# Reworking the tail of the FFN: spike counting and output of the last four tiles, shared between VectorE, GpSimd and two PSUM banks

A Trainium2 kernel in raw Bass, reviewed for correctness before it was run.

## The reference

~~~python
import numpy as np
import jax
import jax.numpy as jnp
def _softmax(x, axis=-1):
    return jax.nn.softmax(x, axis=axis)
def _gelu(x):
    return jax.nn.gelu(x, approximate=True)
def _silu(x):
    return jax.nn.silu(x)
def _sigmoid(x):
    return jax.nn.sigmoid(x)
def _layernorm(x, axis=-1, eps=1e-05):
    m = jnp.mean(x, axis=axis, keepdims=True)
    v = jnp.var(x, axis=axis, keepdims=True)
    return (x - m) / jnp.sqrt(v + eps)
def _scatter_add(tgt, idx, src, axis=0):
    return tgt.at[idx].add(src)
def _segment_sum(src, seg, n):
    return jax.ops.segment_sum(src, seg, n)
kernel_name = 'mk_seq_preln_d1_jaxref_r4_2c2511'
def setup_inputs(seed: int=0):
    np.random.seed(seed)
    _w = jnp.asarray
    def _L0_attn_setup():
        import jax, jax.numpy as jnp
        import numpy as np
        B, N, D = (4, 1024, 256)
        H, DH = (16, 64)
        EPS = 1e-06
        key = jax.random.key(seed)
        ks = jax.random.split(key, 6)
        s = 1.0 / np.sqrt(D)
        return {'x': jax.random.normal(ks[0], (B, N, D), dtype=jnp.float32), 'Wq': jax.random.normal(ks[1], (D, H * DH), dtype=jnp.float32) * s, 'Wk': jax.random.normal(ks[2], (D, H * DH), dtype=jnp.float32) * s, 'Wv': jax.random.normal(ks[3], (D, H * DH), dtype=jnp.float32) * s, 'Wo': jax.random.normal(ks[4], (H * DH, D), dtype=jnp.float32) * s, 'bo': jnp.zeros((D,), dtype=jnp.float32)}
    _L0_attn_in = _L0_attn_setup()
    def _L0_ffn_setup():
        import jax, jax.numpy as jnp
        import numpy as np
        import math
        BETA = 0.9
        THRESHOLD = 1.0
        NUM_STEPS = 5
        ALPHA = 2.0
        @jax.custom_vjp
        def spike_fn(u):
            return (u > 0).astype(u.dtype)
        def _spike_fwd(u):
            return (spike_fn(u), u)
        def _spike_bwd(u, g):
            s = jnp.pi / 2.0 * ALPHA * u
            return (g * (ALPHA / 2.0) / (1.0 + s * s),)
        spike_fn.defvjp(_spike_fwd, _spike_bwd)
        key = jax.random.key(seed)
        k1, k2, k3 = jax.random.split(key, 3)
        n_embd = 256
        x = jax.random.normal(k1, (4, 512, n_embd), dtype=jnp.float32)
        W_fc = jax.random.normal(k2, (4 * n_embd, n_embd), dtype=jnp.float32) / math.sqrt(n_embd)
        W_proj = jax.random.normal(k3, (n_embd, 4 * n_embd), dtype=jnp.float32) / math.sqrt(4 * n_embd)
        return {'x': x, 'W_fc': W_fc, 'W_proj': W_proj}
    _L0_ffn_in = _L0_ffn_setup()
    _d = {'L0_attn_x': _L0_attn_in['x'], 'L0_attn_Wq': _L0_attn_in['Wq'], 'L0_attn_Wk': _L0_attn_in['Wk'], 'L0_attn_Wv': _L0_attn_in['Wv'], 'L0_attn_Wo': _L0_attn_in['Wo'], 'L0_attn_bo': _L0_attn_in['bo'], 'L0_ffn_W_fc': _L0_ffn_in['W_fc'], 'L0_ffn_W_proj': _L0_ffn_in['W_proj']}
    _x0 = _d['L0_attn_x']
    _d['L0_attn_x'] = jax.random.normal(jax.random.fold_in(jax.random.key(seed), 1), (4, 2048, 256), dtype=_x0.dtype)
    del _x0
    return _d
def reference(L0_attn_x, L0_attn_Wq, L0_attn_Wk, L0_attn_Wv, L0_attn_Wo, L0_attn_bo, L0_ffn_W_fc, L0_ffn_W_proj):
    def _L0_attn_ref(x, Wq, Wk, Wv, Wo, bo):
        import jax, jax.numpy as jnp
        import numpy as np
        B, N, D = (4, 1024, 256)
        H, DH = (16, 64)
        EPS = 1e-06
        def split_heads(t):
            b, n, _ = t.shape
            return t.reshape(b, n, H, DH).transpose(0, 2, 1, 3)
        q = split_heads(x @ Wq)
        k = split_heads(x @ Wk)
        v = split_heads(x @ Wv)
        q = jax.nn.elu(q) + 1.0
        k = jax.nn.elu(k) + 1.0
        k_sum = k.sum(axis=2)
        z = jnp.einsum('bhnd,bhd->bhn', q, k_sum)[..., None] + EPS
        kv = jnp.einsum('bhnd,bhne->bhde', k, v)
        out = jnp.einsum('bhnd,bhde->bhne', q, kv) / z
        out = out.transpose(0, 2, 1, 3).reshape(x.shape[0], x.shape[1], H * DH)
        return out @ Wo + bo
    def _L0_ffn_ref(x, W_fc, W_proj):
        import jax, jax.numpy as jnp
        import numpy as np
        import math
        BETA = 0.9
        THRESHOLD = 1.0
        NUM_STEPS = 5
        ALPHA = 2.0
        @jax.custom_vjp
        def spike_fn(u):
            return (u > 0).astype(u.dtype)
        def _spike_fwd(u):
            return (spike_fn(u), u)
        def _spike_bwd(u, g):
            s = jnp.pi / 2.0 * ALPHA * u
            return (g * (ALPHA / 2.0) / (1.0 + s * s),)
        spike_fn.defvjp(_spike_fwd, _spike_bwd)
        h = jnp.square(jax.nn.relu(jnp.einsum('bsd,fd->bsf', x, W_fc)))
        y = jnp.einsum('bsf,df->bsd', h, W_proj)
        def step(mem, _):
            reset = jax.lax.stop_gradient(spike_fn(mem - THRESHOLD))
            mem_new = BETA * mem + y - reset * THRESHOLD
            spk = spike_fn(mem_new - THRESHOLD)
            return (mem_new, spk)
        mem0 = jnp.zeros_like(y)
        _, spks = jax.lax.scan(step, mem0, None, length=NUM_STEPS)
        return jnp.sum(spks, axis=0) / NUM_STEPS
    x = L0_attn_x
    x = x + _L0_attn_ref(_layernorm(x, axis=-1), L0_attn_Wq, L0_attn_Wk, L0_attn_Wv, L0_attn_Wo, L0_attn_bo)
    x = x + _L0_ffn_ref(_layernorm(x, axis=-1), L0_ffn_W_fc, L0_ffn_W_proj)
    return x
_drawn_inputs = setup_inputs
def setup_inputs(seed=0):
    import zlib
    import numpy as np
    out = dict(_drawn_inputs(seed))
    spreads = {'L0_attn_bo': (0.0, 0.1)}
    factors = {'L0_attn_Wq': 3.478}
    for name, (base, spread) in spreads.items():
        noise = np.random.default_rng([zlib.crc32(name.encode()), seed]).standard_normal(out[name].shape)
        drawn = base * np.exp(spread * noise) if base else spread * noise
        out[name] = jnp.asarray(drawn.astype(out[name].dtype))
    for name, factor in factors.items():
        out[name] = (out[name] * factor).astype(out[name].dtype)
    return out
~~~

## The kernel before

This version passed the check below.

Parts that the change does not touch are left out, as marked.

~~~python
from contextlib import ExitStack
import concourse.bass as bass
import numpy as np
from concourse import mybir
ACT = mybir.ActivationFunctionType
ALU = mybir.AluOpType
AX = mybir.AxisListType
F32 = mybir.dt.float32
F16 = mybir.dt.float16
P = 128
HI, LO = 0, 1
PRODUCTS = ((HI, HI), (HI, LO), (LO, HI))
LN_EPS = 1e-5
EXP_LN_SET = 6
Z_EPS = 1e-6
QK_SCALE = 16.0
FC_SCALE = 16.0
PROJ_SCALE = 256.0
QN_SCALE = 256.0
M_SCALE = 64.0
def spike_thresholds(beta=0.9, threshold=1.0, steps=5):
    f = np.float32
# ... lines 23 to 43 left out
def build(nc, x_in, Wq_in, Wk_in, Wv_in, Wo_in, bo_in, Wfc_in, Wproj_in, out):
    B, N, D = x_in.shape
    HD = Wq_in.shape[1]
    F = Wfc_in.shape[0]
    DH = 64
    H = HD // DH
    C2 = D // P
    PAIRS = HD // P
    FB = F // P
    TILES = B * N // P
    BT = TILES // B
    CHUNKS = TILES // 4
    HALF = 512
    assert (D, HD, F, N) == (256, 1024, 1024, 2048)
    THRESHOLDS = spike_thresholds()
    x_rows = x_in.rearrange("b n d -> (b n) d")
    out_rows = out.rearrange("b n d -> (b n) d")
    xT_spill = nc.dram_tensor("xT_spill", [TILES * P, 2 * D], F16).ap()
    ks_rows = nc.dram_tensor("ks_rows", [B, HD], F32).ap()
    ctx = ExitStack()
    with ctx:
        def sb(name, shape, dt):
            return ctx.enter_context(nc.sbuf_tensor(name, shape, dt))
        def sem(name):
            return ctx.enter_context(nc.semaphore(name))
        def sems(name, n):
            return [sem(f"{name}{i}") for i in range(n)]
        wq = sb("wq", [P, 2, C2, HD], F16)
# ... lines 72 to 120 left out
        proj = ctx.enter_context(nc.psum_tensor("proj", [P, 2, HD], F32))
        acc = ctx.enter_context(nc.psum_tensor("acc", [P, 4, HALF], F32))
# ... lines 123 to 142 left out
        chain_free = sem("chain_free")
        m_hi = sem("m_hi")
        xT_loaded = sems("xT_loaded", 4)
        xT_early_loaded = sem("xT_early_loaded")
        xb_loaded = sems("xb_loaded", 4)
        q_proj, q_neg, q_exp, q_elu = sem("q_proj"), sem("q_neg"), sem("q_exp"), sem("q_elu")
        q_ks, q_z, q_zeps, q_rz = sem("q_ks"), sem("q_z"), sem("q_zeps"), sem("q_rz")
        q_norm, q_hi, q_lo = sem("q_norm"), sem("q_hi"), sem("q_lo")
        qT_ready = sems("qT_ready", 4)
        o_done, x_biased, x2_done = sem("o_done"), sem("x_biased"), sem("x2_done")
        x2_half = sem("x2_half")
        xn2T_ready = sems("xn2T_ready", 4)
        f1_done, h_relu, h_sq, h_hi, h_lo = (sem(n) for n in ("f1_done", "h_relu", "h_sq", "h_hi", "h_lo"))
        f2_done = sem("f2_done")
        spike_steps = sem("spike_steps")
        out_ready = sem("out_ready")
        out_stored = sems("out_stored", 4)
        last_stored = sem("last_stored")
        class LayerNorm:
            def __init__(self, name):
                self.bn, self.stats = sem(name + "_bn"), sem(name + "_stats")
                self.log, self.seed = sem(name + "_log"), sem(name + "_seed")
                self.newton = sem(name + "_newton")
                self.norm, self.hi, self.lo = sem(name + "_norm"), sem(name + "_hi"), sem(name + "_lo")
                self.centred = sem(name + "_centred")
        ln1, ln2 = LayerNorm("ln1"), LayerNorm("ln2")
        block = ctx.enter_context(nc.Block())
        def live(n):
            return 0 <= n < TILES
        def rows(n):
            return slice(n * P, (n + 1) * P)
        def x2_at(n):
            return x2[:, n % 8 * D:(n % 8 + 1) * D]
        def m_at(b, part, j):
# ... lines 177 to 181 left out
        WIDE = range(8, TILES - 8)
# ... lines 183 to 185 left out
            return n + 2
        CENTRED = 4
        def k_feat(n):
            return feat[:, n % 4, :]
        EARLY = 4
        def q_feat(n):
            if n < EARLY:
                return q_early_odd if n % 2 else q_early_even
            return feat[:, n % 4, :]
        def q_half(n, part):
            return q16_early[n % 2][:, part, :] if n < EARLY else feat16[:, n % 2, part, :]
        def qT_at(n):
            return qT_early[:, n, :, :] if n < 2 else qT[:, n % 4, :, :]
        def y_at(n):
            return acc[:, 1 - (n % 2 if n >= TILES - 6 else 0), 0:D]
        M_JOBS = 2
        def in_order(b):
            return [("kv", b, 0)] + [("m", b, i) for i in range(M_JOBS)]
        JOBS = [job for b in range(B) for job in in_order(b)]
        GUESTS = {20: ("kv", 0, 0), 22: ("m", 0, 0), 24: ("m", 0, 1), 27: ("q", 0), 33: ("q", 1),
                  36: ("kv", 1, 0), 38: ("m", 1, 0), 40: ("m", 1, 1), 44: ("q", 2), 49: ("q", 3),
                  52: ("kv", 2, 0), 54: ("m", 2, 0), 56: ("m", 2, 1)}
        Q_GUESTS = {guest[1]: n for n, guest in GUESTS.items() if guest[0] == "q"}
        def border(n):
            return n in GUESTS and n % BT == 1
        def q_guest(n, after):
            return next((tile for tile, at in Q_GUESTS.items() if at + after == n), None)
        USERS = []
        for n in range(TILES):
            if n + 1 < TILES:
                USERS.append(("k", n + 1))
            if n in GUESTS:
                USERS.append(GUESTS[n])
        LATE = {7: ("kv", B - 1, 0), 26: ("m", B - 1, 0), 29: ("m", B - 1, 1)}
# ... lines 220 to 244 left out
            return proj[:, slot("kv", b, 0), 0:HALF]
        def ks_bank(b):
            return proj[:, slot("kv", b, 0), HALF:HALF + PAIRS * 32]
        def m_half(b, i, side, qq):
            return proj[:, slot("m", b, i), side * HALF + qq * D:side * HALF + (qq + 1) * D]
        def o_bank(n):
            return acc[:, n % 2 if n < 6 else 0, 0:D]
        o_wide = acc[:, 0, :]
        o_right = acc[:, 0, D:2 * D]
        FILLED = 11
        def o_step(n):
            return n + 3
        def f1_step(n):
            return n + 7
        HALVED = TILES - 4
        def spikes_done(n):
            return 5 * (n + max(0, n - HALVED))
        def outs_done(n):
            return n + max(0, n - HALVED)
        def f2_step(n):
            return n + 9
        def at(step_of, t):
            return [n for n in range(TILES) if step_of(n) == t]
        STEPS = range(FILLED, TILES + 11)
        def blocks_of(n):
            return (2 * n, 2 * n + 1)
        def flat(w, part):
            return w[:, part, :, :].rearrange("p c n -> p (c n)")
        SPLIT = {"k": (QK_SCALE, 3, [flat(wk, part) for part in (HI, LO)]),
                 "fc": (FC_SCALE, 0, [wnat[:, 0, part, :] for part in (HI, LO)]),
                 "proj": (PROJ_SCALE, 1, [wnat[:, 1, part, :] for part in (HI, LO)]),
                 "q": (QK_SCALE, 2, [flat(wq, part) for part in (HI, LO)])}
        PIECES = [("k", i) for i in (0, 2, 1, 3)] + [(w, i) for w in ("fc", "proj", "q") for i in range(4)]
        SPLIT_AT = {n: PIECES[4 + i] for i, n in enumerate((5, 6, 7, 8, 9, 10, 11, 12, 13, 14, 15, 18))}
# ... lines 279 to 283 left out
        def _(sp):
# ... lines 285 to 304 left out
            def turn_xn(n):
                sp.wait_ge(ln1.lo, n + 1)
                wait_past(sp, k_proj, n - 3)
                wait_past(sp, xnT_spilled[n % 4], 16 * (n // 4))
# ... lines 309 to 343 left out
            LOADS = {2: ("fc", "fc"), 3: ("fc", "fc")}
# ... lines 345 to 389 left out
            def load_xT(n):
                wait_past(sp, q_proj, n - 3)
                sp.dma_start(xT[:, n % 4, :, :].rearrange("p a b -> p (a b)"), xT_spill[rows(n), :]
                             ).then_inc(xT_loaded[n % 4], 16)
            def load_x_b(n):
                wait_past(sp, x2_done, n - 3)
                load_x(n, xb_loaded)
            def turn_xn2(n):
                sp.wait_ge(ln2.lo, n + 1)
                wait_past(sp, f1_done, 4 * (n // 2 - 3))
                u = n % 2
                sp.dma_start_transpose(xn2T[:, n // 2 % 4, :, u * P:(u + 1) * P],
                                       xnat[:, n % 4, :, :].rearrange("p h d -> p (h d)")).then_inc(xn2T_ready[n % 4], 16)
            def store_out(n):
                if n == TILES - 1:
                    sp.wait_ge(out_ready, outs_done(n) + 1)
                    sp.dma_start(out_rows[rows(n), 0:P], out_t[:, n % 4, 0:P]).then_inc(out_stored[n % 4], 16)
                else:
                    sp.wait_ge(out_ready, outs_done(n + 1))
                    sp.dma_start(out_rows[rows(n), :], out_t[:, n % 4, :]).then_inc(out_stored[n % 4], 16)
            def load_first_xT(n):
                sp.wait_ge(xnT_spilled[n % 4], 16 * CHUNKS)
                sp.wait_ge(k_proj, TILES - 3 + n - EARLY)
                load_xT(n)
            load_first_xT(4)
            sp.wait_ge(ln1.norm, TILES)
            load_x_b(0)
            load_x_b(1)
            load_first_xT(5)
            load_x_b(2)
            load_x_b(3)
            load_first_xT(6)
            load_first_xT(7)
            load_xT(8)
# ... lines 424 to 463 left out
            for u in range(4):
                sp.wait_ge(out_stored[u], 16 * CHUNKS)
        @block.tensor
        def _(pe):
# ... lines 468 to 477 left out
            def first_k_tile():
                pe.wait_ge(xnT_ready[0], 16)
                for right, lefts, ready in ((HI, (HI, LO), w_hi), (LO, (HI,), w_split)):
                    for half in range(2):
# ... lines 482 to 488 left out
                        if right == LO:
                            mm.then_inc(k_proj if half else k_half_proj, 1)
            def q_tile(n):
                if n < EARLY:
# ... lines 493 to 502 left out
            def g_tile(n):
                b, first = n // BT, n % BT == 0
                pe.wait_ge(k_lo, k_done(n))
                for c2 in range(C2):
                    for half in range(2):
                        if first:
                            wait_past(pe, g_copied[c2], 2 * (b - 1) + half + 1)
                        for i, (left, right) in enumerate(PRODUCTS):
                            mm = pe.matmul(acc[:, c2 * 2 + half, :], xnat[:, n % 4, left, c2 * P:(c2 + 1) * P],
                                           feat16[:, n % 2, right, half * HALF:(half + 1) * HALF],
                                           start=(first and i == 0), stop=True, skip_group_check=True)
                mm.then_inc(g_done, 1)
            def ks_job(b):
                pe.wait_ge(k_added, BT * (b + 1))
# ... lines 517 to 521 left out
            def kv_job(b):
                for slot in range(PAIRS):
                    for c2 in range(C2):
                        for side in range(2):
                            head = 4 * (slot % 4) + 2 * side + slot // 4
                            cols = slice(head * DH, (head + 1) * DH)
                            mm = pe.matmul(kv_bank(b)[side * DH:(side + 1) * DH, slot * DH:(slot + 1) * DH],
                                           wv[:, c2, cols], gT[:, b % 2, c2, cols], start=(c2 == 0), stop=(c2 == C2 - 1))
                mm.then_inc(chain_full, 1)
            def m_job(b, i):
                pe.wait_ge(chain_free, through("kv", b, 0))
                for qq in range(2):
                    for s in range(2):
                        for side in range(2):
                            slot = 4 * s + 2 * i + qq
                            own = slice(side * DH, (side + 1) * DH)
                            mm = pe.matmul(m_half(b, i, side, qq)[s * DH:(s + 1) * DH, :],
                                           kvT[own, b % 2, slot * DH:(slot + 1) * DH], wo[own, slot, :],
                                           start=True, stop=True)
                mm.then_inc(chain_full, 1)
            def guest_job(kind, *which):
                if kind == "q":
# ... lines 544 to 561 left out
            keep_warm(13)
            pe.wait_ge(ln1.lo, 1)
            keep_warm(4)
            pe.wait_ge(w_split, 1)
# ... lines 566 to 569 left out
            keep_warm(4)
            pe.wait_ge(ln1.lo, 2)
            keep_warm(2)
            first_k_tile()
# ... lines 574 to 587 left out
            def o_tile(n):
                pe.wait_ge(qT_ready[n % 4], 32 * (n // 4 + 1))
                wait_past(pe, x2_done, n - 1 if n < 6 else n)
                if n % BT == 0:
                    pe.wait_ge(chain_free, through("m", n // BT, M_JOBS - 1))
# ... lines 593 to 599 left out
                else:
                    i = 0
                    for j in range(PAIRS):
                        for left, right in PRODUCTS:
                            i += 1
                            mm = pe.matmul(o_bank(n), qT_at(n)[:, left * PAIRS + j, :], m_at(n // BT, right, j),
                                           start=(i == 1), stop=(i == PAIRS * len(PRODUCTS)))
                mm.then_inc(o_done, 1)
            def f1_group(k):
                pair, g = k // 4, k % 4
                if g == 0:
                    for n in (2 * pair, 2 * pair + 1):
                        pe.wait_ge(xn2T_ready[n % 4], 16 * (n // 4 + 1))
                wait_past(pe, h_relu, k - 1)
                for f in (2 * g, 2 * g + 1):
                    i = 0
                    for c2 in range(C2):
                        for left, right in PRODUCTS:
                            i += 1
                            mm = pe.matmul(acc[:, 2 + g % 2, f % 2 * 2 * P:(f % 2 + 1) * 2 * P],
                                           wfcT[:, left, f * C2 + c2, :], xn2T[:, pair % 4, right * C2 + c2, :],
                                           start=(i == 1), stop=(i == C2 * len(PRODUCTS)))
                mm.then_inc(f1_done, 1)
            def f1_half(n):
                for k in blocks_of(n):
                    f1_group(k)
            def f2_tile(n):
                pair, u = n // 2, n % 2
                last = n == TILES - 2
                if u == 0:
                    pe.wait_ge(h_lo, 4 * pair + (2 if last else 4))
                if n == 0:
                    pe.wait_ge(x2_done, 6)
                if n == TILES - 5:
                    pe.wait_ge(x2_done, TILES)
                wait_past(pe, spike_steps, spikes_done(n - (n > TILES - 6)))
                i = 0
                for f in range(FB):
                    if last and f >= FB // 2 and f % 2 == 0:
                        pe.wait_ge(h_lo, 4 * pair + f // 2 + 1)
                    for left, right in PRODUCTS:
                        i += 1
                        mm = pe.matmul(y_at(n), h[:, pair % 2, left, f, u * P:(u + 1) * P], wpT[:, right, f::FB, :],
                                       start=(i == 1), stop=(i == FB * len(PRODUCTS)))
                mm.then_inc(f2_done, 1)
            pe.wait_ge(g_copied[0], 2 * B)
            o_tile(0)
            o_tile(1)
            o_tile(2)
            guest_job("kv", B - 1, 0)
            o_tile(3)
            q_tile(7)
            o_tile(4)
            for i in range(4):
                pe.wait_ge(w_turned[i], 64)
            q_tile(8)
            f1_half(0)
            q_tile(9)
            f1_half(1)
            o_tile(5)
# ... lines 660 to 679 left out
        def _(act):
# ... lines 681 to 686 left out
            def xn_hi(ln, n):
                act.wait_ge(ln.norm, n + 1)
                act.activation(xnat[:, n % 4, HI, :], xn[:, n % 2, :], ACT.Copy).then_inc(ln.hi, 1)
            def neg_part(place, dst, neg):
                act.activation(dst, place, ACT.Relu, scale=-1.0 / QK_SCALE).then_inc(neg, 1)
# ... lines 692 to 720 left out
            def centre_a(n):
                wait_past(act, ln1.lo, n - 1)
                act.activation(xn[:, n % 2, :], x_t[:, n % 4, :], ACT.Identity, bias=mv[:, n % 4, 0:1],
                               scale=-1.0).then_inc(ln1.norm, 1)
# ... lines 725 to 814 left out
            def centre(n):
                wait_past(act, ln2.lo, n - 1)
                act.activation(xn[:, n % 2, :], x2_at(n), ACT.Identity, bias=mv[:, n % 4, 0:1],
                               scale=-1.0).then_inc(ln2.centred, 1)
            def xn_hi_b(n):
                wait_past(act, xn2T_ready[n % 4], 16 * (n // 4))
                act.wait_ge(ln2.centred, n + 1)
                act.wait_ge(ln2.newton, 6 * (n // 2) + 5 + n % 2)
                act.activation(xnat[:, n % 4, HI, :], xn[:, n % 2, :], ACT.Copy,
                               scale=newt[:, n % 4, 2:3]).then_inc(ln2.hi, 1)
            def relu_block(k):
                act.wait_ge(f1_done, k + 1)
                wait_past(act, h_sq, k - 1)
                act.activation(h_r[:, k % 2, :], acc[:, 2 + k % 2, :], ACT.Relu,
                               scale=1.0 / FC_SCALE ** 2).then_inc(h_relu, 1)
            def square_block(k):
                act.wait_ge(h_relu, k + 1)
                wait_past(act, h_lo, k - 3)
                act.activation(h_f[:, k % 4, :], h_r[:, k % 2, :], ACT.Square, scale=FC_SCALE).then_inc(h_sq, 1)
            def h_hi_block(k):
                pair, g = k // 4, k % 4
                act.wait_ge(h_sq, k + 1)
                if pair == 1:
                    act.wait_ge(chain_full, through("kv", B - 1, 0))
                wait_past(act, f2_done, 2 * (pair - 1))
                act.activation(h[:, pair % 2, HI, 2 * g:2 * g + 2, :].rearrange("p f n -> p (f n)"), h_f[:, k % 4, :],
                               ACT.Copy).then_inc(h_hi, 1)
            def seed_pair(pair):
                u = 2 * pair % 4
                act.wait_ge(ln2.stats, 2 * pair + 2)
                act.activation(logv[:, u:u + 2], mv[:, u:u + 2, 1], ACT.Ln, bias=eps[:, :]).then_inc(ln2.log, 1)
                act.wait_ge(ln2.log, pair + 1)
                act.activation(seed[:, u:u + 2], logv[:, u:u + 2], ACT.Exp, scale=-0.5).then_inc(ln2.seed, 1)
                centre(2 * pair)
                centre(2 * pair + 1)
            def hi_pair(pair):
                xn_hi_b(2 * pair)
                xn_hi_b(2 * pair + 1)
# ... lines 853 to 912 left out
                        hi_pair(n // 2)
                for n in at(f1_step, t):
                    if n == TILES - 1:
                        for k in blocks_of(n):
                            relu_block(k)
                            square_block(k)
                            h_hi_block(k)
                    else:
                        relu_of(n)
                        if t == TILES:
                            q_hi_tile(t - 1)
                        h_hi_of(n)
                if live(t - 1) and t < TILES:
                    q_hi_tile(t - 1)
            n = TILES - 1
            act.wait_ge(out_ready, outs_done(n) + 2)
            act.dma_start(out_rows[rows(n), P:2 * P], out_t[:, n % 4, P:2 * P]).then_inc(last_stored, 16)
            act.wait_ge(last_stored, 16)
        @block.vector
        def _(dve):
            def ln_stats(ln, src, n):
                dve.bn_stats(bn6[:, n % 4, :], src).then_inc(ln.bn, 1)
                dve.wait_ge(ln.bn, n + 1)
                dve.bn_aggr(mv[:, n % 4, :], bn6[:, n % 4, :]).then_inc(ln.stats, 1)
            def newton(ln, n):
                u = n % 4
                r0, p, q, r1 = seed[:, u:u + 1], newt[:, u, 0:1], newt[:, u, 1:2], newt[:, u, 2:3]
                dve.wait_ge(ln.seed, n + 1)
                dve.tensor_scalar(p, mv[:, u, 1:2], LN_EPS, r0, ALU.add, ALU.mult).then_inc(ln.newton, 1)
                sign = -1.0 if n < CENTRED else 1.0
                dve.wait_ge(ln.newton, 3 * n + 1)
                dve.tensor_scalar(q, p, r0, -0.5 * sign, ALU.mult, ALU.mult).then_inc(ln.newton, 1)
                dve.wait_ge(ln.newton, 3 * n + 2)
                dve.tensor_scalar(r1, q, 1.5 * sign, r0, ALU.add, ALU.mult).then_inc(ln.newton, 1)
            def normalise(ln, src, n):
                u = n % 4
                dve.wait_ge(ln.newton, 3 * n + 3)
                dve.tensor_scalar(xn[:, n % 2, :], src, mv[:, u, 0:1], newt[:, u, 2:3],
                                  ALU.subtract, ALU.mult).then_inc(ln.norm, 1)
            def scaled_lo(ln, n):
                dve.wait_ge(ln.hi, n + 1)
                dve.scalar_tensor_tensor(out=xnat[:, n % 4, LO, :], in0=xn[:, n % 2, :], scalar=newt[:, n % 4, 2:3],
                                         in1=xnat[:, n % 4, HI, :], op0=ALU.mult, op1=ALU.subtract).then_inc(ln.lo, 1)
            def xn_lo(n):
                dve.wait_ge(ln1.hi, n + 1)
                dve.tensor_tensor(xnat[:, n % 4, LO, :], xn[:, n % 2, :], xnat[:, n % 4, HI, :],
                                  ALU.subtract).then_inc(ln1.lo, 1)
            def elu_plus_one(place, dst):
                return dve.scalar_tensor_tensor(out=dst, in0=place, scalar=QK_SCALE,
# ... lines 962 to 967 left out
            def copy_g(b):
# ... lines 969 to 971 left out
                for half in range(2):
                    dve.tensor_copy(gT[:, b % 2, 1, half * HALF:(half + 1) * HALF], acc[:, 2 + half, :]).then_inc(g_copied[1], 1)
            def take_ks(b):
                dve.wait_ge(ks_full, b + 1)
# ... lines 976 to 982 left out
                dve.wait_ge(rk_ready, b + 1)
                dve.tensor_scalar(rks[:, b, :], rk[:, b, :], M_SCALE, None, ALU.mult).then_inc(rks_ready, 1)
            def stats_a(n):
                dve.wait_ge(xa_loaded[n % 4], 16 * (n // 4 + 1))
# ... lines 987 to 1010 left out
            def m_lo_job(b, i):
                dve.wait_ge(chain_full, through("m", b, i))
                dve.wait_ge(rks_ready, b + 1)
                for side in range(2):
                    dve.wait_ge(m_hi, PAIRS * b + 4 * i + 2 * side + 2)
                    for qq in range(2):
                        j = 2 * (2 * i + qq) + side
                        lo = dve.scalar_tensor_tensor(
                            out=m_at(b, LO, j), in0=m_half(b, i, side, qq), scalar=rks[:, b, j:j + 1],
                            in1=m_at(b, HI, j), op0=ALU.mult, op1=ALU.subtract)
                lo.then_inc(chain_free, 1)
            def q_elu_tile(n):
                dve.wait_ge(q_exp, n + 1)
                elu_plus_one(q_place(n), q_feat(n)).then_inc(q_elu, 1)
            def q_times_ks(n):
                dve.wait_ge(q_elu, n + 1)
                if n % BT == 0:
                    dve.wait_ge(ks_loaded[n // BT], 16)
                dve.tensor_tensor(q_feat(n), q_feat(n), ks_at(n // BT), ALU.mult).then_inc(q_ks, 1)
            def q_reduce(n):
                dve.wait_ge(q_ks, n + 1)
                dve.tensor_reduce(zsum[:, n % 2, :], q_feat(n).rearrange("p (h d) -> p h d", h=H), AX.X, ALU.add
                                  ).then_inc(q_z, 1)
            def q_eps(n):
                dve.wait_ge(q_z, n + 1)
                dve.tensor_scalar(zeps[:, n % 2, :], zsum[:, n % 2, :], Z_EPS * QK_SCALE ** 2, 1.0 / QN_SCALE,
                                  ALU.add, ALU.mult).then_inc(q_zeps, 1)
            def q_inverse(n):
                dve.wait_ge(q_zeps, n + 1)
# ... lines 1040 to 1065 left out
            for n in range(TILES + 1):
# ... lines 1067 to 1100 left out
                if q_guest(n, 4) is not None:
                    q_reduce(q_guest(n, 4))
            def spike_step(n, k):
                y = y_at(n)
                level = THRESHOLDS[k] * PROJ_SCALE
                if k == 0:
                    dve.wait_ge(f2_done, n + 1)
                    wait_past(dve, out_ready, n)
                    dve.tensor_scalar(spikes[:, :], y, level, None, ALU.is_gt).then_inc(spike_steps, 1)
                else:
                    dve.wait_ge(spike_steps, 5 * n + k)
                    dve.scalar_tensor_tensor(out=spikes[:, :], in0=y, scalar=level, in1=spikes[:, :],
                                             op0=ALU.is_gt, op1=ALU.add).then_inc(spike_steps, 1)
            def write_out(n):
                dve.wait_ge(spike_steps, 5 * n + 5)
                wait_past(dve, out_stored[n % 4], 16 * (n // 4))
                dve.scalar_tensor_tensor(out=out_t[:, n % 4, :], in0=spikes[:, :], scalar=1.0 / len(THRESHOLDS),
                                         in1=x2_at(n), op0=ALU.mult, op1=ALU.add).then_inc(out_ready, 1)
            def halved_spikes(n):
                def cols(half):
                    return slice(half * P, (half + 1) * P)
                for k in range(5):
                    level = THRESHOLDS[k] * PROJ_SCALE
                    for half in range(2):
                        own, y = spikes[:, cols(half)], y_at(n)[:, cols(half)]
                        if k == 0:
                            dve.wait_ge(f2_done, n + 1)
                            dve.wait_ge(out_ready, outs_done(n))
                            dve.tensor_scalar(own, y, level, None, ALU.is_gt).then_inc(spike_steps, 1)
                        else:
                            dve.wait_ge(spike_steps, spikes_done(n) + 2 * k - 1 + half)
                            dve.scalar_tensor_tensor(out=own, in0=y, scalar=level, in1=own,
                                                     op0=ALU.is_gt, op1=ALU.add).then_inc(spike_steps, 1)
                wait_past(dve, out_stored[n % 4], 16 * (n // 4))
                for half in range(2):
                    dve.wait_ge(spike_steps, spikes_done(n) + 9 + half)
                    dve.scalar_tensor_tensor(out=out_t[:, n % 4, cols(half)], in0=spikes[:, cols(half)],
                                             scalar=1.0 / len(THRESHOLDS), in1=x2_at(n)[:, cols(half)],
                                             op0=ALU.mult, op1=ALU.add).then_inc(out_ready, 1)
            def residual(n):
                if n == 0:
                    for u in range(EARLY):
                        dve.wait_ge(qT_ready[u], 32)
                dve.wait_ge(o_done, n + 1)
                dve.wait_ge(x_biased, n + 1)
                so_far = x_t[:, n % 4, :]
                if n in WIDE:
                    dve.scalar_tensor_tensor(out=x2_at(n), in0=o_right, scalar=1.0 / (QN_SCALE * M_SCALE),
                                             in1=so_far, op0=ALU.mult, op1=ALU.add).then_inc(x2_half, 1)
                    dve.wait_ge(x2_half, WIDE.index(n) + 1)
                    so_far = x2_at(n)
                dve.scalar_tensor_tensor(out=x2_at(n), in0=o_bank(n), scalar=1.0 / (QN_SCALE * M_SCALE),
                                         in1=so_far, op0=ALU.mult, op1=ALU.add).then_inc(x2_done, 1)
            def stats_b(n):
                dve.wait_ge(x2_done, n + 1)
                ln_stats(ln2, x2_at(n), n)
            Q_STEPS = (q_elu_tile, q_times_ks, q_reduce, q_eps, q_inverse)
            def sum_of_q(n):
                for step in Q_STEPS[1:]:
                    step(n)
            def fresh(n):
                residual(n)
                stats_b(n)
            def newton_pair(pair):
                dve.wait_ge(ln2.seed, pair + 1)
                for stage in range(3):
                    for i in range(2):
# ... lines 1168 to 1171 left out
                        else:
                            dve.wait_ge(ln2.newton, 6 * pair + 2 * stage - 1 + i)
                            if stage == 1:
                                done = dve.tensor_scalar(q, p, r0, 0.5, ALU.mult, ALU.mult)
                            else:
                                done = dve.tensor_scalar(r1, q, -1.5, r0, ALU.add, ALU.mult)
                        done.then_inc(ln2.newton, 1)
            def lo_pair(pair):
                scaled_lo(ln2, 2 * pair)
                scaled_lo(ln2, 2 * pair + 1)
# ... lines 1182 to 1208 left out
            lo_pair(2)
            fresh(6)
            q_elu_tile(10)
            for k in range(5):
                spike_step(0, k)
            sum_of_q(10)
            write_out(0)
            fresh(7)
            for t in STEPS:
                spiking = at(f2_step, t - 1)
                if live(t) and t + 1 not in LATE:
                    q_elu_tile(t)
                for n in at(o_step, t - 1):
                    if n % 2:
                        newton_pair(n // 2)
                if t == TILES - 1:
                    for n in spiking:
                        for k in range(5):
                            spike_step(n, k)
                    sum_of_q(t)
                else:
                    for k in range(5):
                        for n in spiking:
                            if n < HALVED:
                                spike_step(n, k)
                        if live(t) and k < 4:
                            Q_STEPS[k + 1](t)
                for n in spiking:
                    if n < HALVED:
                        write_out(n)
                    else:
                        halved_spikes(n)
                for n in at(o_step, t - 1):
                    if n % 2:
                        lo_pair(n // 2)
                if t + 1 in LATE:
                    m_lo_job(*LATE[t + 1][1:])
                if t + 2 in LATE:
                    q_elu_tile(t + 1)
                for n in at(o_step, t):
                    fresh(n)
        @block.gpsimd
        def _(pool):
            def add_k(n):
                b = n // BT
                pool.wait_ge(k_elu, k_done(n))
                if n < TILES - 3:
                    pool.wait_ge(ln1.lo, n + 4)
                else:
                    pool.wait_ge(k_lo, k_done(min(n + 1, TILES - 1)))
                if n % BT == 0:
                    wait_past(pool, ks_full, b - 1)
                    pool.tensor_copy(kacc[:, b % 2, :], k_feat(n)).then_inc(k_added, 1)
                else:
                    pool.wait_ge(k_added, n)
                    pool.tensor_tensor(kacc[:, b % 2, :], kacc[:, b % 2, :], k_feat(n), ALU.add).then_inc(k_added, 1)
            def normalise_q(n, part=0, parts=1):
                own = slice(part * H // parts, (part + 1) * H // parts)
                heads = q_feat(n).rearrange("p (h d) -> p h d", h=H)[:, own, :]
                pool.wait_ge(q_rz, n + 1)
                done = pool.tensor_tensor(heads, heads,
                                          rz[:, n % 2, own].unsqueeze(2).to_broadcast([P, H // parts, DH]), ALU.mult)
                if part == parts - 1:
                    done.then_inc(q_norm, 1)
            def q_lo_tile(n, part=0, parts=1):
                own = slice(part * HD // parts, (part + 1) * HD // parts)
                pool.wait_ge(q_hi, n + 1)
                done = pool.tensor_tensor(q_half(n, LO)[:, own], q_feat(n)[:, own], q_half(n, HI)[:, own], ALU.subtract)
                if part == parts - 1:
                    done.then_inc(q_lo, 1)
            for n in range(TILES):
                add_k(n)
# ... lines 1281 to 1285 left out
            def bias_x(n):
                pool.wait_ge(xb_loaded[n % 4], 16 * (n // 4 + 1))
                pool.tensor_tensor(x_t[:, n % 4, :], x_t[:, n % 4, :], bo_all[:, :], ALU.add).then_inc(x_biased, 1)
            def h_lo_block(k):
                pair, g = k // 4, k % 4
                hi, lo = (h[:, pair % 2, part, 2 * g:2 * g + 2, :].rearrange("p f n -> p (f n)") for part in (HI, LO))
                pool.wait_ge(h_hi, k + 1)
                pool.tensor_tensor(lo, h_f[:, k % 4, :], hi, ALU.subtract).then_inc(h_lo, 1)
            def h_lo_of(n):
                for k in blocks_of(n):
                    h_lo_block(k)
            pool.wait_ge(w_loaded["bo"], 16)
            bias_x(0)
            bias_x(1)
# ... lines 1300 to 1321 left out
            q_lo_tile(9)
            h_lo_of(3)
            normalise_q(10)
            bias_x(10)
            for t in STEPS:
                if t > FILLED and live(t - 2) and t <= TILES:
                    q_lo_tile(t - 2)
                if t > FILLED and live(t - 1):
                    normalise_q(t - 1)
                if t == TILES:
                    q_lo_tile(t - 1)
                if live(t):
                    bias_x(t)
                for n in at(f1_step, t):
                    h_lo_of(n)
_INS = ['L0_attn_x', 'L0_attn_Wq', 'L0_attn_Wk', 'L0_attn_Wv', 'L0_attn_Wo', 'L0_attn_bo', 'L0_ffn_W_fc', 'L0_ffn_W_proj']
def kernel(**inputs):
    import numpy as _np
    import concourse.bacc as _bacc
    from concourse import mybir as _mybir
    from concourse.bass_utils import run_bass_kernel_spmd as _run
    nc = _bacc.Bacc("TRN2", target_bir_lowering=False, num_devices=1)
    arrays, args = {}, []
    for name in _INS:
        a = _np.ascontiguousarray(inputs[name])
        arrays[f"in_{name}_dram"] = a
        args.append(nc.dram_tensor(f"in_{name}_dram", a.shape, _mybir.dt.from_np(a.dtype), kind="ExternalInput").ap())
    shape = arrays["in_L0_attn_x_dram"].shape
    args.append(nc.dram_tensor("out_0_dram", shape, _mybir.dt.float32, kind="ExternalOutput").ap())
    build(nc, *args)
    r = _run(nc, [arrays], core_ids=[0])
    return r.results[0]["out_0_dram"]
~~~

## The change

The change shortens the end of the kernel, where the last four tiles are counted in column halves. Each half gets its own step semaphore. Tiles 60 to 62 keep their counts in separate buffers, reusing the layer-norm scratch `xn`, so that GpSimd can scale them and add the residual while VectorE goes on. For the last tile TensorE computes the two column halves into two PSUM banks with separate completions, so VectorE can start the first half while the second is still being multiplied, and each half is stored as soon as it is written.

~~~diff
--- before.py
+++ after.py
@@ -154,10 +154,13 @@
         xn2T_ready = sems("xn2T_ready", 4)
         f1_done, h_relu, h_sq, h_hi, h_lo = (sem(n) for n in ("f1_done", "h_relu", "h_sq", "h_hi", "h_lo"))
         f2_done = sem("f2_done")
         spike_steps = sem("spike_steps")
+        half_steps = sems("half_steps", 2)
+        shares = sem("shares")
         out_ready = sem("out_ready")
         out_stored = sems("out_stored", 4)
+        last_ready = sem("last_ready")
         last_stored = sem("last_stored")
         class LayerNorm:
             def __init__(self, name):
                 self.bn, self.stats = sem(name + "_bn"), sem(name + "_stats")
@@ -197,8 +200,14 @@
         def qT_at(n):
             return qT_early[:, n, :, :] if n < 2 else qT[:, n % 4, :, :]
         def y_at(n):
             return acc[:, 1 - (n % 2 if n >= TILES - 6 else 0), 0:D]
+        def last_y(half):
+            return (y_at(TILES - 1) if half == 0 else acc[:, 2, 0:D])[:, 0:P]
+        def spikes_at(n):
+            return spikes[:, :] if n < HALVED or n == HALVED + 2 else xn[:, n % 2, :]
+        def half_cols(half):
+            return slice(half * P, (half + 1) * P)
         M_JOBS = 2
         def in_order(b):
             return [("kv", b, 0)] + [("m", b, i) for i in range(M_JOBS)]
         JOBS = [job for b in range(B) for job in in_order(b)]
@@ -256,12 +265,8 @@
             return n + 3
         def f1_step(n):
             return n + 7
         HALVED = TILES - 4
-        def spikes_done(n):
-            return 5 * (n + max(0, n - HALVED))
-        def outs_done(n):
-            return n + max(0, n - HALVED)
         def f2_step(n):
             return n + 9
         def at(step_of, t):
             return [n for n in range(TILES) if step_of(n) == t]
@@ -401,12 +406,12 @@
                 sp.dma_start_transpose(xn2T[:, n // 2 % 4, :, u * P:(u + 1) * P],
                                        xnat[:, n % 4, :, :].rearrange("p h d -> p (h d)")).then_inc(xn2T_ready[n % 4], 16)
             def store_out(n):
                 if n == TILES - 1:
-                    sp.wait_ge(out_ready, outs_done(n) + 1)
+                    sp.wait_ge(last_ready, 1)
                     sp.dma_start(out_rows[rows(n), 0:P], out_t[:, n % 4, 0:P]).then_inc(out_stored[n % 4], 16)
                 else:
-                    sp.wait_ge(out_ready, outs_done(n + 1))
+                    sp.wait_ge(out_ready, n + 1)
                     sp.dma_start(out_rows[rows(n), :], out_t[:, n % 4, :]).then_inc(out_stored[n % 4], 16)
             def load_first_xT(n):
                 sp.wait_ge(xnT_spilled[n % 4], 16 * CHUNKS)
                 sp.wait_ge(k_proj, TILES - 3 + n - EARLY)
@@ -631,18 +636,28 @@
                 if n == 0:
                     pe.wait_ge(x2_done, 6)
                 if n == TILES - 5:
                     pe.wait_ge(x2_done, TILES)
-                wait_past(pe, spike_steps, spikes_done(n - (n > TILES - 6)))
-                i = 0
-                for f in range(FB):
-                    if last and f >= FB // 2 and f % 2 == 0:
-                        pe.wait_ge(h_lo, 4 * pair + f // 2 + 1)
-                    for left, right in PRODUCTS:
-                        i += 1
-                        mm = pe.matmul(y_at(n), h[:, pair % 2, left, f, u * P:(u + 1) * P], wpT[:, right, f::FB, :],
-                                       start=(i == 1), stop=(i == FB * len(PRODUCTS)))
-                mm.then_inc(f2_done, 1)
+                before = n - (n > TILES - 6)
+                wait_past(pe, spike_steps, 5 * min(before, HALVED))
+                for done in half_steps:
+                    wait_past(pe, done, 5 * (before - HALVED))
+                if n == TILES - 1:
+                    pe.wait_ge(h_relu, 4 * pair + 4)
+                for half in range(2 if n == TILES - 1 else 1):
+                    i = 0
+                    for f in range(FB):
+                        if last and f >= FB // 2 and f % 2 == 0:
+                            pe.wait_ge(h_lo, 4 * pair + f // 2 + 1)
+                        for left, right in PRODUCTS:
+                            i += 1
+                            if n == TILES - 1:
+                                y, w = last_y(half), wpT[:, right, half * FB + f, :]
+                            else:
+                                y, w = y_at(n), wpT[:, right, f::FB, :]
+                            mm = pe.matmul(y, h[:, pair % 2, left, f, u * P:(u + 1) * P], w,
+                                           start=(i == 1), stop=(i == FB * len(PRODUCTS)))
+                    mm.then_inc(f2_done, 1)
             pe.wait_ge(g_copied[0], 2 * B)
             o_tile(0)
             o_tile(1)
             o_tile(2)
@@ -924,9 +939,9 @@
                         h_hi_of(n)
                 if live(t - 1) and t < TILES:
                     q_hi_tile(t - 1)
             n = TILES - 1
-            act.wait_ge(out_ready, outs_done(n) + 2)
+            act.wait_ge(last_ready, 2)
             act.dma_start(out_rows[rows(n), P:2 * P], out_t[:, n % 4, P:2 * P]).then_inc(last_stored, 16)
             act.wait_ge(last_stored, 16)
         @block.vector
         def _(dve):
@@ -1115,29 +1130,43 @@
                 dve.wait_ge(spike_steps, 5 * n + 5)
                 wait_past(dve, out_stored[n % 4], 16 * (n // 4))
                 dve.scalar_tensor_tensor(out=out_t[:, n % 4, :], in0=spikes[:, :], scalar=1.0 / len(THRESHOLDS),
                                          in1=x2_at(n), op0=ALU.mult, op1=ALU.add).then_inc(out_ready, 1)
+            def half_step(n, k, half):
+                y = last_y(half) if n == TILES - 1 else y_at(n)[:, half_cols(half)]
+                own, level = spikes_at(n)[:, half_cols(half)], THRESHOLDS[k] * PROJ_SCALE
+                if k == 0:
+                    dve.wait_ge(f2_done, n + 1 + (half if n == TILES - 1 else 0))
+                    dve.wait_ge(ln2.lo, TILES)
+                    dve.wait_ge(out_ready, max(n - 2, HALVED))
+                    dve.tensor_scalar(own, y, level, None, ALU.is_gt).then_inc(half_steps[half], 1)
+                else:
+                    dve.wait_ge(half_steps[half], 5 * (n - HALVED) + k)
+                    dve.scalar_tensor_tensor(out=own, in0=y, scalar=level, in1=own,
+                                             op0=ALU.is_gt, op1=ALU.add).then_inc(half_steps[half], 1)
+            def write_half(half):
+                n = TILES - 1
+                dve.wait_ge(half_steps[half], 5 * (n - HALVED) + 5)
+                dve.wait_ge(out_stored[n % 4], 16 * (n // 4))
+                dve.scalar_tensor_tensor(out=out_t[:, n % 4, half_cols(half)], in0=spikes_at(n)[:, half_cols(half)],
+                                         scalar=1.0 / len(THRESHOLDS), in1=x2_at(n)[:, half_cols(half)],
+                                         op0=ALU.mult, op1=ALU.add).then_inc(last_ready, 1)
             def halved_spikes(n):
-                def cols(half):
-                    return slice(half * P, (half + 1) * P)
                 for k in range(5):
-                    level = THRESHOLDS[k] * PROJ_SCALE
                     for half in range(2):
-                        own, y = spikes[:, cols(half)], y_at(n)[:, cols(half)]
-                        if k == 0:
-                            dve.wait_ge(f2_done, n + 1)
-                            dve.wait_ge(out_ready, outs_done(n))
-                            dve.tensor_scalar(own, y, level, None, ALU.is_gt).then_inc(spike_steps, 1)
-                        else:
-                            dve.wait_ge(spike_steps, spikes_done(n) + 2 * k - 1 + half)
-                            dve.scalar_tensor_tensor(out=own, in0=y, scalar=level, in1=own,
-                                                     op0=ALU.is_gt, op1=ALU.add).then_inc(spike_steps, 1)
-                wait_past(dve, out_stored[n % 4], 16 * (n // 4))
-                for half in range(2):
-                    dve.wait_ge(spike_steps, spikes_done(n) + 9 + half)
-                    dve.scalar_tensor_tensor(out=out_t[:, n % 4, cols(half)], in0=spikes[:, cols(half)],
-                                             scalar=1.0 / len(THRESHOLDS), in1=x2_at(n)[:, cols(half)],
-                                             op0=ALU.mult, op1=ALU.add).then_inc(out_ready, 1)
+                        half_step(n, k, half)
+            def last_spikes(n):
+                for k in range(3):
+                    half_step(n, k, 0)
+                half_step(n, 0, 1)
+                half_step(n, 3, 0)
+                half_step(n, 1, 1)
+                half_step(n, 4, 0)
+                half_step(n, 2, 1)
+                write_half(0)
+                half_step(n, 3, 1)
+                half_step(n, 4, 1)
+                write_half(1)
             def residual(n):
                 if n == 0:
                     for u in range(EARLY):
                         dve.wait_ge(qT_ready[u], 32)
@@ -1220,25 +1249,21 @@
                     q_elu_tile(t)
                 for n in at(o_step, t - 1):
                     if n % 2:
                         newton_pair(n // 2)
-                if t == TILES - 1:
+                for k in range(5):
                     for n in spiking:
-                        for k in range(5):
+                        if n < HALVED:
                             spike_step(n, k)
-                    sum_of_q(t)
-                else:
-                    for k in range(5):
-                        for n in spiking:
-                            if n < HALVED:
-                                spike_step(n, k)
-                        if live(t) and k < 4:
-                            Q_STEPS[k + 1](t)
+                    if live(t) and k < 4:
+                        Q_STEPS[k + 1](t)
                 for n in spiking:
                     if n < HALVED:
                         write_out(n)
+                    elif n < TILES - 1:
+                        halved_spikes(n)
                     else:
-                        halved_spikes(n)
+                        last_spikes(n)
                 for n in at(o_step, t - 1):
                     if n % 2:
                         lo_pair(n // 2)
                 if t + 1 in LATE:
@@ -1333,8 +1358,17 @@
                 if live(t):
                     bias_x(t)
                 for n in at(f1_step, t):
                     h_lo_of(n)
+            for n in range(HALVED, TILES - 1):
+                for done in half_steps:
+                    pool.wait_ge(done, 5 * (n - HALVED) + 5)
+                pool.tensor_scalar(spikes_at(n), spikes_at(n), 1.0 / len(THRESHOLDS), None, ALU.mult).then_inc(shares, 1)
+                pool.wait_ge(shares, n - HALVED + 1)
+                pool.wait_ge(x2_done, n + 1)
+                pool.wait_ge(out_ready, n)
+                pool.wait_ge(out_stored[n % 4], 16 * (n // 4))
+                pool.tensor_tensor(out_t[:, n % 4, :], spikes_at(n), x2_at(n), ALU.add).then_inc(out_ready, 1)
 _INS = ['L0_attn_x', 'L0_attn_Wq', 'L0_attn_Wk', 'L0_attn_Wv', 'L0_attn_Wo', 'L0_attn_bo', 'L0_ffn_W_fc', 'L0_ffn_W_proj']
 def kernel(**inputs):
     import numpy as _np
     import concourse.bacc as _bacc
~~~

## The check

The check is the build for the chip, then a run in the instruction-level simulator with its race detector on. The run must end, and the outputs must be finite and agree with the reference within bounds. The ways it can end:

A. it passes
B. a data race: two accesses to the same memory (SBUF, PSUM or DRAM) that nothing orders, a PSUM bank conflict among them
C. a semaphore race: a wait that different increments can meet, or an increment or clear that is not ordered with a wait and can change what the wait sees
D. deadlock or hang: instructions wait on each other for ever, whether the build finds the cycle, the simulator stops, or the run times out
E. NaN or inf turns up in an output or on the way
F. wrong values: finite, but they differ from the reference by more than the check allows
G. a read of memory that was never written or still holds another tile's data, or an access out of bounds
H. the build refuses the kernel: no space, an operand or instruction that the hardware rules do not allow, or a check of the builder such as low-precision accumulation
I. the chip stops the program with an error

## The review, before the run

Constants: TILES = 64, HALVED = 60, CHUNKS = 16. The new path covers tiles 60 to 63.

**PSUM banks.** `y_at` gives bank 1 for tiles 58, 60 and 62, and bank 0 for 59, 61 and 63.
- With `before = n - (n > TILES - 6)`, tile 60 waits for `spike_steps` 295 (tile 58 counted) and tile 61 for 300 (tile 59).
- Tile 62 waits for both `half_steps` at 5 (tile 60), and tile 63 for 10 (tile 61). Each is the previous user of that bank.
- The second half of tile 63 goes to bank 2. `pe.wait_ge(h_relu, 4 * pair + 4)` is 128, which covers every ReLU read of that bank. Safe.

**Weights of tile 63.** `wpT[:, right, half * FB + f, :]` is one of the two blocks that `f::FB` selects, so columns and values agree. `last_y` uses columns 0:P in either bank on both engines.

**`f2_done`.** Tiles 0 to 62 give one increment each and tile 63 gives two. VectorE's waits are `n + 1` and, for the second half, 65. Right.

**`out_ready`.** VectorE brings it to 60 with tiles 0 to 59. GpSimd then adds one each for tiles 60, 61 and 62, after `pool.wait_ge(out_ready, n)`, so the two incrementers are ordered. After tile n is written the value is n + 1. `store_out` waits for n + 1, which is right. Tile 63 uses `last_ready` with 1 and 2, which is also right.

**`out_t`.** GpSimd and `write_half` both wait for `out_stored[n % 4]` at 240, so tiles 56 to 59 have left. Safe.

**`xn` taken over as counter.** `dve.wait_ge(ln2.lo, TILES)` follows the last `scaled_lo`, which itself waited for ACT's read through `ln.hi`. Tiles 60 and 61 may overwrite it.

**Counter buffers among the four tiles.** This place deserves the least trust. `spikes_at` gives:
- tile 60: `xn[:, 0, :]`
- tile 61: `xn[:, 1, :]`
- tile 62: `spikes`
- tile 63: `xn[:, 1, :]` again, since 63 % 2 = 1

GpSimd rewrites tile 61's buffer in place (`pool.tensor_scalar(spikes_at(n), spikes_at(n), ...)`), then reads it in the `tensor_tensor` into `out_t`. That work ends when `out_ready` becomes 62.

VectorE's first write for tile 63 is guarded by `dve.wait_ge(out_ready, max(n - 2, HALVED))`. For n = 63 this is 61, which says only that tile 60 has been written. Reusing a buffer two tiles later needs n - 1 = 62. The value 61 would suit a rotation in which tile 63 takes tile 60's buffer, but it does not.

Other edges that might order the two:
- `f2_done` at 64 comes from TensorE, which waited for `half_steps` at 10. Those are VectorE's own increments, made before GpSimd starts on tile 61.
- `h_lo` is incremented by GpSimd before its final loop.
- `ln2.lo` is older still, and `out_stored[3]` at 240 is tile 59's store and is awaited only in `write_half`.
- Tile 62's `half_step` waits for `out_ready` at 60 only.

So nothing orders GpSimd's read and write of `xn[:, 1, :]` for tile 61 before VectorE's `tensor_scalar(own, y, level, ...)` for tile 63. In time, tile 62's ten half steps probably give GpSimd enough room, so values may come out right, but a detector that goes by ordering will report the pair. Tile 62 itself is fine: the previous user of `spikes` is tile 59, and `out_ready` at 60 covers it.

**Progress.** GpSimd's loop follows all its `h_lo` work, so TensorE never waits on it. `last_spikes` keeps k ascending in each half, with waits 15 + k and a final 20, all met by VectorE's own increments. No cycle found.

**VectorE at t = 63.** Interleaving `spike_step` with `Q_STEPS` there is the order of every other step. Safe.

**Numerics and build.** Scaling by 0.2 and then adding matches the old fused operation if `spikes` is fp32; its declaration is not shown. The four extra semaphores are few, and GpSimd touches no PSUM.

Chances: A 0.10, B 0.81, C 0.02, D 0.02, E 0.005, F 0.02, G 0.005, H 0.015, I 0.005.

Forecast: B

## The result

The version failed with a data race.

~~~text
RaceCondition: Single-core race (core 0)
WRITE(xn) without proper synchronization with prior op READ(xn) which is Pool instruction #409, but this WRITE is only synchronized with Pool instructions through #407.
Prior Instruction I-17407 :  PL TensorTensor wait:S[out_stored1]>=240 out=[dt.float32@out_t_set+256:[[1024, 128], [1, 256]]] in=[dt.float32@xn_set+256:[[512, 128], [1, 256]], dt.float32@x2_set+1280:[[2048, 128], [1, 256]]] op=AluOpType.add  update:S[out_ready]++1
Current Instruction I-16436 : DVE TensorScalarPtr wait:S[out_ready]>=61 out=[dt.float32@xn_set+256:[[512, 128], [1, 128]]] in=[dt.float32@acc_set:[[2048, 128], [1, 128]], 62.51374053955078] op0=AluOpType.is_gt reverse0=False op1=AluOpType.bypass reverse1=False apply_transpose=False is_tensor_scalar_addr=False is_scalar_tensor_tensor=False is_tensor_tensor_scan=False negate_second_output=False  update:S[half_steps0]++1
~~~

## The repair

A later version passed the same check. Against the failing version:

~~~diff
--- before.py
+++ after.py
@@ -1131,19 +1131,19 @@
                 wait_past(dve, out_stored[n % 4], 16 * (n // 4))
                 dve.scalar_tensor_tensor(out=out_t[:, n % 4, :], in0=spikes[:, :], scalar=1.0 / len(THRESHOLDS),
                                          in1=x2_at(n), op0=ALU.mult, op1=ALU.add).then_inc(out_ready, 1)
             def half_step(n, k, half):
                 y = last_y(half) if n == TILES - 1 else y_at(n)[:, half_cols(half)]
                 own, level = spikes_at(n)[:, half_cols(half)], THRESHOLDS[k] * PROJ_SCALE
                 if k == 0:
                     dve.wait_ge(f2_done, n + 1 + (half if n == TILES - 1 else 0))
                     dve.wait_ge(ln2.lo, TILES)
-                    dve.wait_ge(out_ready, max(n - 2, HALVED))
+                    dve.wait_ge(out_ready, n - 1 if n == TILES - 1 else HALVED)
                     dve.tensor_scalar(own, y, level, None, ALU.is_gt).then_inc(half_steps[half], 1)
                 else:
                     dve.wait_ge(half_steps[half], 5 * (n - HALVED) + k)
                     dve.scalar_tensor_tensor(out=own, in0=y, scalar=level, in1=own,
                                              op0=ALU.is_gt, op1=ALU.add).then_inc(half_steps[half], 1)
             def write_half(half):
                 n = TILES - 1
                 dve.wait_ge(half_steps[half], 5 * (n - HALVED) + 5)
                 dve.wait_ge(out_stored[n % 4], 16 * (n // 4))
~~~

## Why

**The fault.** Two lines do not fit each other. The first picks the counter buffer: `return spikes[:, :] if n < HALVED or n == HALVED + 2 else xn[:, n % 2, :]`. With HALVED = 60 it gives tile 60 `xn[:, 0, :]`, tile 61 `xn[:, 1, :]`, tile 62 `spikes` and tile 63 `xn[:, 1, :]` again. So tile 63 takes over tile 61's buffer.

The second line guards the first write of each counter: `dve.wait_ge(out_ready, max(n - 2, HALVED))`. For tiles 60, 61 and 62 it waits for 60, and for tile 63 it waits for 61. GpSimd raises `out_ready` from n to n + 1 when the `tensor_tensor` of tile n completes. A value of 61 therefore says only that the tiles up to 60 are finished. Tile 61's buffer is free at 62.

**How the message comes about.** The prior instruction is GpSimd's addition.
- It waits on `S[out_stored1]>=240`, so n % 4 is 1.
- It reads `xn_set+256`, which is `xn[:, 1, :]`.
- It reads `x2_set+1280`, which is slot 5 of 256 columns. Since 61 % 8 = 5, this is tile 61.

The current instruction is VectorE's `is_gt` into the first 128 columns of the same `xn` half. It reads `acc` at offset 0, waits for `S[out_ready]>=61` and increments `half_steps0`. That is `half_step(63, 0, 0)`. Tile 61 also uses this buffer, but its wait would be 60.

The message says that the write is synchronised through Pool instruction #407, while the read is #409. This fits #407 being tile 60's addition and #408 and #409 being tile 61's scaling and addition. That numbering is an inference, since #409 is the only Pool instruction that the message prints in full.

**No other edge closes the gap.** VectorE's `f2_done` wait of 64 follows TensorE's wait for `half_steps` at 10. Those are VectorE's own increments, made before GpSimd may start on tile 61. The last `h_lo` increment comes before GpSimd's final loop. `out_stored[3]` is awaited in `write_half`, after the write. On `out_ready`, tile 62 waits for no more than 60.

**The repair.** One line changes, to `dve.wait_ge(out_ready, n - 1 if n == TILES - 1 else HALVED)`. Tiles 60 to 62 still wait for 60, so only tile 63 differs: 62 instead of 61. The increment to 62 rides on the `tensor_tensor` that does the last read of tile 61's buffer. GpSimd's in-place scaling precedes that read through `shares`. Both halves of tile 63 call `half_step` with k = 0, so both are covered.

This is a real ordering and not a silenced check. It adds no cycle: GpSimd's work on tile 61 needs `half_steps` at 10, `x2_done`, `out_ready` at 61 and an old store, none of which depends on the counting of tile 63. The repaired version passed.

**What has nothing to do with it.** The two PSUM banks of tile 63, the extra `f2_done` increment, `last_ready`, the changed `store_out` waits and the weight slices are unchanged by the repair and stand in the version that passed.

**Not settled.** No run shows whether the simulated values would have been right without the detector.

## On a chip

It could do harm on a chip: if VectorE reached tile 63 before GpSimd had finished with `xn[:, 1, :]`, the rows of tile 61 could receive counts of tile 63, and tile 63 could count on top of scaled values. The Trainium skill, "Trainium Architecture — The Big Picture", says that the engines run in parallel and that unsynchronised access to the same memory is a real hazard. By the code, VectorE does ten half steps of tile 62 first, so GpSimd may usually win; how often it would lose is not run.

## The review in hindsight

The forecast was right, and so was the cause. The deciding step was to write out `spikes_at` for all four tiles, which showed tile 63 landing on tile 61's buffer because 63 % 2 = 1. The review then put the wait into numbers: `max(n - 2, HALVED)` is 61, while the release of that buffer is the step to 62. The tool reported exactly this pair, with the wait at 61.

It also did the work that a forecast of a race needs. It went through `f2_done`, `h_lo`, `ln2.lo`, `out_stored[3]` and tile 62's own wait, and showed that each is raised too early or awaited too late to order the two accesses. It kept the likely timing apart from the ordering and did not let the ten half steps of tile 62 count as a guard.

The remaining checks, on banks, `out_t`, `f2_done` and the progress of the loops, agree with the repair, which needed none of those lines. No real flaw is visible in it.

## What to carry to other kernels

When a buffer's index and the wait that guards its reuse are written as separate formulas, list for each trip the buffer, its previous user and the semaphore value that user leaves on completion, and compare that value with the wait. A special case in the rotation, such as one trip that goes to a different buffer, need not change the reuse distance of the trips after it: here tile 62 goes elsewhere, yet tile 63 still takes the buffer of two tiles before. When a consumer moves to another engine, the wait that guards the reuse must cover that engine's last read. Work that lies between the two accesses in time is not an ordering: the detector here reported the pair in spite of it, and the version that waits on the last reader's increment passed.
